# Moving part of the table row sums to ScalarE, with TensorE and VectorE work reordered around it

A Trainium2 kernel in raw Bass, reviewed for correctness before it was run.

## The reference

~~~python
import numpy as np
import jax
import jax.numpy as jnp
def _softmax(x, axis=-1):
    return jax.nn.softmax(x, axis=axis)
def _gelu(x):
    return jax.nn.gelu(x, approximate=True)
def _silu(x):
    return jax.nn.silu(x)
def _sigmoid(x):
    return jax.nn.sigmoid(x)
def _layernorm(x, axis=-1, eps=1e-05):
    m = jnp.mean(x, axis=axis, keepdims=True)
    v = jnp.var(x, axis=axis, keepdims=True)
    return (x - m) / jnp.sqrt(v + eps)
def _scatter_add(tgt, idx, src, axis=0):
    return tgt.at[idx].add(src)
def _segment_sum(src, seg, n):
    return jax.ops.segment_sum(src, seg, n)
kernel_name = 'mk_dlrm_tower_d1_rec_r8_59fab8'
def setup_inputs(seed: int=0):
    np.random.seed(seed)
    _w = jnp.asarray
    def _rec_inputs():
        import jax
        import jax.numpy as jnp
        _tk = jax.random.key(seed)
        dense_ctx = jax.random.normal(jax.random.fold_in(_tk, 190), (512, 16), jnp.float32)
        ids = jnp.stack([jax.random.randint(jax.random.fold_in(_tk, 200 + f), (512,), 0, v, jnp.int32) for f, v in enumerate([1250, 12500, 1250, 1250, 1000, 1000, 125000, 12500, 1250, 125000, 1250, 1000, 12500, 1000, 1000, 12500, 1000, 125000, 1250, 1000, 12500, 1250, 1000, 1250, 1000, 1250, 1000, 1250, 1000, 12500, 1250, 1000, 1250, 12500, 1250, 1250, 1000, 1000, 1000])], axis=1)
        tbl_0 = 0.05 * jax.random.normal(jax.random.fold_in(_tk, 500 + 0), (1250, 64), jnp.float32)
        tbl_1 = 0.05 * jax.random.normal(jax.random.fold_in(_tk, 500 + 1), (12500, 64), jnp.float32)
        tbl_2 = 0.05 * jax.random.normal(jax.random.fold_in(_tk, 500 + 2), (1250, 64), jnp.float32)
        tbl_3 = 0.05 * jax.random.normal(jax.random.fold_in(_tk, 500 + 3), (1250, 64), jnp.float32)
        tbl_4 = 0.05 * jax.random.normal(jax.random.fold_in(_tk, 500 + 4), (1000, 64), jnp.float32)
        tbl_5 = 0.05 * jax.random.normal(jax.random.fold_in(_tk, 500 + 5), (1000, 64), jnp.float32)
        tbl_6 = 0.05 * jax.random.normal(jax.random.fold_in(_tk, 500 + 6), (125000, 64), jnp.float32)
        tbl_7 = 0.05 * jax.random.normal(jax.random.fold_in(_tk, 500 + 7), (12500, 64), jnp.float32)
        tbl_8 = 0.05 * jax.random.normal(jax.random.fold_in(_tk, 500 + 8), (1250, 64), jnp.float32)
        tbl_9 = 0.05 * jax.random.normal(jax.random.fold_in(_tk, 500 + 9), (125000, 64), jnp.float32)
        tbl_10 = 0.05 * jax.random.normal(jax.random.fold_in(_tk, 500 + 10), (1250, 64), jnp.float32)
        tbl_11 = 0.05 * jax.random.normal(jax.random.fold_in(_tk, 500 + 11), (1000, 64), jnp.float32)
        tbl_12 = 0.05 * jax.random.normal(jax.random.fold_in(_tk, 500 + 12), (12500, 64), jnp.float32)
        tbl_13 = 0.05 * jax.random.normal(jax.random.fold_in(_tk, 500 + 13), (1000, 64), jnp.float32)
        tbl_14 = 0.05 * jax.random.normal(jax.random.fold_in(_tk, 500 + 14), (1000, 64), jnp.float32)
        tbl_15 = 0.05 * jax.random.normal(jax.random.fold_in(_tk, 500 + 15), (12500, 64), jnp.float32)
        tbl_16 = 0.05 * jax.random.normal(jax.random.fold_in(_tk, 500 + 16), (1000, 64), jnp.float32)
        tbl_17 = 0.05 * jax.random.normal(jax.random.fold_in(_tk, 500 + 17), (125000, 64), jnp.float32)
        tbl_18 = 0.05 * jax.random.normal(jax.random.fold_in(_tk, 500 + 18), (1250, 64), jnp.float32)
        tbl_19 = 0.05 * jax.random.normal(jax.random.fold_in(_tk, 500 + 19), (1000, 64), jnp.float32)
        tbl_20 = 0.05 * jax.random.normal(jax.random.fold_in(_tk, 500 + 20), (12500, 64), jnp.float32)
        tbl_21 = 0.05 * jax.random.normal(jax.random.fold_in(_tk, 500 + 21), (1250, 64), jnp.float32)
        tbl_22 = 0.05 * jax.random.normal(jax.random.fold_in(_tk, 500 + 22), (1000, 64), jnp.float32)
        tbl_23 = 0.05 * jax.random.normal(jax.random.fold_in(_tk, 500 + 23), (1250, 64), jnp.float32)
        tbl_24 = 0.05 * jax.random.normal(jax.random.fold_in(_tk, 500 + 24), (1000, 64), jnp.float32)
        tbl_25 = 0.05 * jax.random.normal(jax.random.fold_in(_tk, 500 + 25), (1250, 64), jnp.float32)
        tbl_26 = 0.05 * jax.random.normal(jax.random.fold_in(_tk, 500 + 26), (1000, 64), jnp.float32)
        tbl_27 = 0.05 * jax.random.normal(jax.random.fold_in(_tk, 500 + 27), (1250, 64), jnp.float32)
        tbl_28 = 0.05 * jax.random.normal(jax.random.fold_in(_tk, 500 + 28), (1000, 64), jnp.float32)
        tbl_29 = 0.05 * jax.random.normal(jax.random.fold_in(_tk, 500 + 29), (12500, 64), jnp.float32)
        tbl_30 = 0.05 * jax.random.normal(jax.random.fold_in(_tk, 500 + 30), (1250, 64), jnp.float32)
        tbl_31 = 0.05 * jax.random.normal(jax.random.fold_in(_tk, 500 + 31), (1000, 64), jnp.float32)
        tbl_32 = 0.05 * jax.random.normal(jax.random.fold_in(_tk, 500 + 32), (1250, 64), jnp.float32)
        tbl_33 = 0.05 * jax.random.normal(jax.random.fold_in(_tk, 500 + 33), (12500, 64), jnp.float32)
        tbl_34 = 0.05 * jax.random.normal(jax.random.fold_in(_tk, 500 + 34), (1250, 64), jnp.float32)
        tbl_35 = 0.05 * jax.random.normal(jax.random.fold_in(_tk, 500 + 35), (1250, 64), jnp.float32)
        tbl_36 = 0.05 * jax.random.normal(jax.random.fold_in(_tk, 500 + 36), (1000, 64), jnp.float32)
        tbl_37 = 0.05 * jax.random.normal(jax.random.fold_in(_tk, 500 + 37), (1000, 64), jnp.float32)
        tbl_38 = 0.05 * jax.random.normal(jax.random.fold_in(_tk, 500 + 38), (1000, 64), jnp.float32)
        _rk = jax.random.fold_in(_tk, 7)
        W_top1 = 0.0363456 * jax.random.normal(jax.random.fold_in(_tk, 801), (757, 512), jnp.float32)
        W_top2 = 0.0441942 * jax.random.normal(jax.random.fold_in(_tk, 802), (512, 256), jnp.float32)
        W_top3 = 0.0625 * jax.random.normal(jax.random.fold_in(_tk, 803), (256, 1), jnp.float32)
        b_top1 = jnp.zeros((512,), jnp.float32)
        b_top2 = jnp.zeros((256,), jnp.float32)
        return (dense_ctx, ids, tbl_0, tbl_1, tbl_2, tbl_3, tbl_4, tbl_5, tbl_6, tbl_7, tbl_8, tbl_9, tbl_10, tbl_11, tbl_12, tbl_13, tbl_14, tbl_15, tbl_16, tbl_17, tbl_18, tbl_19, tbl_20, tbl_21, tbl_22, tbl_23, tbl_24, tbl_25, tbl_26, tbl_27, tbl_28, tbl_29, tbl_30, tbl_31, tbl_32, tbl_33, tbl_34, tbl_35, tbl_36, tbl_37, tbl_38, W_top1, b_top1, W_top2, b_top2, W_top3)
    dense_ctx, ids, tbl_0, tbl_1, tbl_2, tbl_3, tbl_4, tbl_5, tbl_6, tbl_7, tbl_8, tbl_9, tbl_10, tbl_11, tbl_12, tbl_13, tbl_14, tbl_15, tbl_16, tbl_17, tbl_18, tbl_19, tbl_20, tbl_21, tbl_22, tbl_23, tbl_24, tbl_25, tbl_26, tbl_27, tbl_28, tbl_29, tbl_30, tbl_31, tbl_32, tbl_33, tbl_34, tbl_35, tbl_36, tbl_37, tbl_38, W_top1, b_top1, W_top2, b_top2, W_top3 = _rec_inputs()
    def _L0_rec_setup():
        import jax, jax.numpy as jnp
        import numpy as np
        NUM_FIELDS = 39
        _ROW, _COL = np.triu_indices(NUM_FIELDS, k=1)
        key = jax.random.key(seed)
        x = jax.random.normal(key, (2048, NUM_FIELDS, 64), dtype=jnp.float32)
        return {'x': x}
    _L0_rec_all = _L0_rec_setup()
    _L0_rec_in = {k: v for k, v in _L0_rec_all.items() if k in ()}
    del _L0_rec_all
    return {'dense_ctx': dense_ctx, 'ids': ids, 'tbl_0': tbl_0, 'tbl_1': tbl_1, 'tbl_2': tbl_2, 'tbl_3': tbl_3, 'tbl_4': tbl_4, 'tbl_5': tbl_5, 'tbl_6': tbl_6, 'tbl_7': tbl_7, 'tbl_8': tbl_8, 'tbl_9': tbl_9, 'tbl_10': tbl_10, 'tbl_11': tbl_11, 'tbl_12': tbl_12, 'tbl_13': tbl_13, 'tbl_14': tbl_14, 'tbl_15': tbl_15, 'tbl_16': tbl_16, 'tbl_17': tbl_17, 'tbl_18': tbl_18, 'tbl_19': tbl_19, 'tbl_20': tbl_20, 'tbl_21': tbl_21, 'tbl_22': tbl_22, 'tbl_23': tbl_23, 'tbl_24': tbl_24, 'tbl_25': tbl_25, 'tbl_26': tbl_26, 'tbl_27': tbl_27, 'tbl_28': tbl_28, 'tbl_29': tbl_29, 'tbl_30': tbl_30, 'tbl_31': tbl_31, 'tbl_32': tbl_32, 'tbl_33': tbl_33, 'tbl_34': tbl_34, 'tbl_35': tbl_35, 'tbl_36': tbl_36, 'tbl_37': tbl_37, 'tbl_38': tbl_38, 'W_top1': W_top1, 'b_top1': b_top1, 'W_top2': W_top2, 'b_top2': b_top2, 'W_top3': W_top3}
def reference(dense_ctx, ids, tbl_0, tbl_1, tbl_2, tbl_3, tbl_4, tbl_5, tbl_6, tbl_7, tbl_8, tbl_9, tbl_10, tbl_11, tbl_12, tbl_13, tbl_14, tbl_15, tbl_16, tbl_17, tbl_18, tbl_19, tbl_20, tbl_21, tbl_22, tbl_23, tbl_24, tbl_25, tbl_26, tbl_27, tbl_28, tbl_29, tbl_30, tbl_31, tbl_32, tbl_33, tbl_34, tbl_35, tbl_36, tbl_37, tbl_38, W_top1, b_top1, W_top2, b_top2, W_top3):
    import jax
    import jax.numpy as jnp
    def _L0_rec_ref(x):
        import jax, jax.numpy as jnp
        import numpy as np
        NUM_FIELDS = 39
        _ROW, _COL = np.triu_indices(NUM_FIELDS, k=1)
        s = jnp.sum(x, axis=-1)
        return s[:, _ROW] * s[:, _COL]
    e = jnp.stack([tbl_0[ids[:, 0]], tbl_1[ids[:, 1]], tbl_2[ids[:, 2]], tbl_3[ids[:, 3]], tbl_4[ids[:, 4]], tbl_5[ids[:, 5]], tbl_6[ids[:, 6]], tbl_7[ids[:, 7]], tbl_8[ids[:, 8]], tbl_9[ids[:, 9]], tbl_10[ids[:, 10]], tbl_11[ids[:, 11]], tbl_12[ids[:, 12]], tbl_13[ids[:, 13]], tbl_14[ids[:, 14]], tbl_15[ids[:, 15]], tbl_16[ids[:, 16]], tbl_17[ids[:, 17]], tbl_18[ids[:, 18]], tbl_19[ids[:, 19]], tbl_20[ids[:, 20]], tbl_21[ids[:, 21]], tbl_22[ids[:, 22]], tbl_23[ids[:, 23]], tbl_24[ids[:, 24]], tbl_25[ids[:, 25]], tbl_26[ids[:, 26]], tbl_27[ids[:, 27]], tbl_28[ids[:, 28]], tbl_29[ids[:, 29]], tbl_30[ids[:, 30]], tbl_31[ids[:, 31]], tbl_32[ids[:, 32]], tbl_33[ids[:, 33]], tbl_34[ids[:, 34]], tbl_35[ids[:, 35]], tbl_36[ids[:, 36]], tbl_37[ids[:, 37]], tbl_38[ids[:, 38]]], axis=1)
    z = _L0_rec_ref(e)
    z = z.reshape(z.shape[0], -1)
    h = jnp.concatenate([z, dense_ctx], axis=1)
    h = jnp.maximum(h @ W_top1 + b_top1, 0.0)
    h = jnp.maximum(h @ W_top2 + b_top2, 0.0)
    y = h @ W_top3
    return y
_drawn_inputs = setup_inputs
def setup_inputs(seed=0):
    import zlib
    import numpy as np
    out = dict(_drawn_inputs(seed))
    spreads = {'b_top1': (0.0, 0.1), 'b_top2': (0.0, 0.1)}
    factors = {}
    for name, (base, spread) in spreads.items():
        noise = np.random.default_rng([zlib.crc32(name.encode()), seed]).standard_normal(out[name].shape)
        drawn = base * np.exp(spread * noise) if base else spread * noise
        out[name] = jnp.asarray(drawn.astype(out[name].dtype))
    for name, factor in factors.items():
        out[name] = (out[name] * factor).astype(out[name].dtype)
    return out
~~~

## The kernel before

This version passed the check below.

~~~python
from contextlib import ExitStack
import numpy as np
import concourse.bass as bass
from concourse import mybir
P = 128
BATCH, NUM_FIELDS, DIM, DENSE = 512, 39, 64, 16
HIDDEN1, HIDDEN2 = 512, 256
TILES = BATCH // P
SPLIT = 3
SET = 32
BLOCKS = {0: 10, 1: 98, 2: 10, 3: 10, 4: 8, 5: 8, 6: 977, 7: 98, 8: 10, 9: 977, 10: 10, 11: 8, 12: 98,
          13: 8, 14: 8, 15: 98, 16: 8, 17: 977, 18: 10, 19: 8, 20: 98, 21: 10, 22: 8, 23: 10, 24: 8,
          25: 10, 26: 8, 27: 10, 28: 8, 29: 98, 30: 10, 31: 8, 32: 10, 33: 98, 34: 10, 35: 10, 36: 8,
          37: 8, 38: 8}
WIDE, NARROW = 10, 8
SMALL = [f for f in range(NUM_FIELDS) if BLOCKS[f] == NARROW] + [f for f in range(NUM_FIELDS) if BLOCKS[f] == WIDE]
LARGE = [f for f in range(NUM_FIELDS) if BLOCKS[f] > WIDE]
NS, NL = len(SMALL), len(LARGE)
GROUPS = [(0, 5, NARROW), (5, 5, NARROW), (10, 5, NARROW), (15, 4, WIDE), (19, 4, WIDE), (23, 3, WIDE), (26, 3, WIDE)]
FIRST_BLOCK = [sum(n * b for _, n, b in GROUPS[:g]) for g in range(len(GROUPS) + 1)]
ALL_BLOCKS = FIRST_BLOCK[-1]
SET_START = [0, 10, 19, NS]
PLACE = {}
for _i, _f in enumerate(SMALL):
    _s = max(s for s in range(3) if SET_START[s] <= _i)
    PLACE[_f] = SET * _s + SPLIT * (_i - SET_START[_s])
for _i, _f in enumerate(LARGE):
    PLACE[_f] = SET * 3 + SPLIT * _i
CHUNK_PAIRS = [105, 128, 128, 128, 128, 124]
CHUNK_ROWS = [CHUNK_PAIRS[0] + DENSE + 1] + CHUNK_PAIRS[1:]
CHUNKS = len(CHUNK_PAIRS)
def chunks_of_pairs():
    small = {f: n for n, f in enumerate(SMALL)}
    late = [GROUPS[g][0] for g in (3, 4, 5, 6)]
    both_small, one_large = [[] for _ in range(5)], [[] for _ in range(5)]
    for i in range(NUM_FIELDS):
        for j in range(i + 1, NUM_FIELDS):
            stage = sum(max(small.get(i, -1), small.get(j, -1)) >= n for n in late)
            (both_small if i in small and j in small else one_large)[stage].append((i, j))
    middle = both_small[1] + both_small[2]
    queue = (both_small[0] + middle[:128] + one_large[0] + one_large[1] + one_large[2] + middle[128:]
             + both_small[3] + one_large[3] + both_small[4] + one_large[4])
    assert len(queue) == sum(CHUNK_PAIRS) == NUM_FIELDS * (NUM_FIELDS - 1) // 2
    return [queue[sum(CHUNK_PAIRS[:c]):sum(CHUNK_PAIRS[:c + 1])] for c in range(CHUNKS)]
QUADS = -(-NS // 2)
HALF_SUMMED, HALF_WIDTH = (1, 2), 8
STEPS = [((0,), 0, 4), ((2,), 0, 2), ((1,), 0, 4), ((3,), 0, 2), ((2, 3), 2, 3), ((4,), 0, 3), ((5,), 0, 3),
         ((2, 3, 4, 5), 3, 4)]
EARLY = 3
TURNS = [(0, 64, 0, 4), (96, 128, 0, 2), (0, 96, 0, 4), (96, 128, 2, 3), (64, 96, 0, 4), (64, 96, 0, 4),
         (96, 128, 3, 4)]
def build(nc, ids, tables, large, consts, selectors, quad_w, w1, w2, dense_t, out):
    fp32, bf16, i32 = mybir.dt.float32, mybir.dt.bfloat16, mybir.dt.int32
    ALU, ACT, AX = mybir.AluOpType, mybir.ActivationFunctionType, mybir.AxisListType
    with ExitStack() as ctx:
        def sb(name, shape, dt):
            return ctx.enter_context(nc.sbuf_tensor(name, shape, dt))
        def sem(name):
            return ctx.enter_context(nc.semaphore(name))
        n_ids = TILES * NS
        ids_sb = sb("ids_sb", [P, TILES * NL + 2 * n_ids], i32)
        gather_ids = ids_sb[:, 0:TILES * NL]
        block_ids = ids_sb[:, TILES * NL:TILES * NL + n_ids]
        flat_ids = ids_sb[:, TILES * NL + n_ids:]
        block_of = sb("block_of", [P, n_ids], i32)
        row_of = sb("row_of", [P, n_ids], i32)
        row_sq = sb("row_sq", [P, n_ids], i32)
        row_sq_digit = sb("row_sq_digit", [P, 2, n_ids], i32)
        digits = sb("digits", [P, 3, n_ids], bf16)
        query = sb("query", [3, NS * BATCH], bf16)
        quad_w_sb = sb("quad_w_sb", [3, P], bf16)
        consts_sb = sb("consts_sb", [P, 1 + WIDE + 4 + P], fp32)
        one_minus_sq = consts_sb[:, 0:1]
        block_iota = consts_sb[:, 1:1 + WIDE]
        b2_sb = consts_sb[:, 1 + WIDE:3 + WIDE]
        w3_sb = consts_sb[:, 3 + WIDE:5 + WIDE]
        ident_f = consts_sb[:, 5 + WIDE:]
        sel_sb = sb("sel_sb", [P, 2 * CHUNKS + 1, P], bf16)
        ident = sel_sb[:, 2 * CHUNKS, :]
        tables_sb = sb("tables_sb", [P, ALL_BLOCKS, DIM], fp32)
        gathered = sb("gathered", [P, TILES, NL, DIM], fp32)
        row_sums = sb("row_sums", [P, ALL_BLOCKS], fp32)
        row_rest = sb("row_rest", [P, ALL_BLOCKS], fp32)
        row_parts = sb("row_parts", [P, SPLIT * ALL_BLOCKS], bf16)
        large_sums = sb("large_sums", [P, TILES, NL], fp32)
        large_rest = sb("large_rest", [P, TILES, NL], fp32)
        onehot = sb("onehot", [P, NS, BATCH], bf16)
        mask = sb("mask", [P, TILES * ALL_BLOCKS], bf16)
        masked = sb("masked", [P, 2, 512], fp32)
        parts = sb("parts", [P, TILES, P], bf16)
        parts_t = sb("parts_t", [P, BATCH], bf16)
        zeros = sb("zeros", [P, 512], bf16)
        left = sb("left", [P, 2, 512], fp32)
        z = sb("z", [P, CHUNKS, BATCH], fp32)
        w1_sb = sb("w1_sb", [P, CHUNKS, HIDDEN1], fp32)
        w2_sb = sb("w2_sb", [P, HIDDEN1 // P, HIDDEN2], fp32)
        h1 = sb("h1", [P, HIDDEN1 // P, BATCH], fp32)
        h2 = sb("h2", [P, HIDDEN2 // P, BATCH], fp32)
        warm = sb("warm", [P, 1], fp32)
        y = sb("y", [1, BATCH], fp32)
        h1_ps = ctx.enter_context(nc.psum_tensor("h1_ps", [P, HIDDEN1 // P, 512], fp32))
        pair_ps = ctx.enter_context(nc.psum_tensor("pair_ps", [P, 2, 512], fp32))
        look_ps = ctx.enter_context(nc.psum_tensor("look_ps", [P, 512], fp32))
        turn_ps = ctx.enter_context(nc.psum_tensor("turn_ps", [P, 512], fp32))
        turn_bf = [ps.bitcast(bf16) for ps in [turn_ps[:, :]] * (len(TURNS) - 1) + [pair_ps[:, 0, :]]]
        def half_ps(g):
            return pair_ps[:, g % 2, 0:2 * GROUPS[g][2] * HALF_WIDTH].rearrange("p (c w) -> p c w", w=HALF_WIDTH)
        def quad_banks(u):
            return h1_ps[:, 2 * (u % 2):2 * (u % 2) + 2, :]
        h2_ps = [look_ps, turn_ps]
        y_ps = pair_ps[0:1, 1, :]
        ids_loaded = sem("ids_loaded")
        consts_loaded = sem("consts_loaded")
        quad_w_loaded = sem("quad_w_loaded")
        sel_loaded = sem("sel_loaded")
        tables_loaded = [[sem(f"tables_loaded_{g}_{half}") for half in range(2)] for g in range(len(GROUPS))]
        w1_loaded = [sem(f"w1_loaded_{n}") for n in range(4)]
        w2_loaded = sem("w2_loaded")
        dense_loaded = sem("dense_loaded")
        query_loaded = sem("query_loaded")
        rows_gathered = [sem(f"rows_gathered_{t}") for t in range(TILES)]
        out_stored = sem("out_stored")
        warmup_ready = sem("warmup_ready")
        zeros_set = sem("zeros_set")
        dve_steps = sem("dve_steps")
        digits_ready = sem("digits_ready")
        quads_ready = sem("quads_ready")
        half_summed = sem("half_summed")
        rows_summed = sem("rows_summed")
        onehots_ready = sem("onehots_ready")
        row_parts_ready = sem("row_parts_ready")
        lookups_ready = sem("lookups_ready")
        lookups_masked = sem("lookups_masked")
        small_parts_ready = sem("small_parts_ready")
        large_parts_ready = sem("large_parts_ready")
        turned = sem("turned")
        parts_t_ready = sem("parts_t_ready")
        pairs_selected = sem("pairs_selected")
        left_copied = sem("left_copied")
        z_ready = sem("z_ready")
        layer1_done = sem("layer1_done")
        h1_ready_act = sem("h1_ready_act")
        h1_ready_dve = sem("h1_ready_dve")
        layer2_done = sem("layer2_done")
        h2_ready_act = sem("h2_ready_act")
        h2_ready_dve = sem("h2_ready_dve")
        layer3_done = sem("layer3_done")
        y_ready = sem("y_ready")
        block = ctx.enter_context(nc.Block())
        @block.sync
        def _(sp):
            sp.dma_start(ids_sb[:, :], ids).then_inc(ids_loaded, 16)
            issued = []
            def load(dst, src, loaded):
                if len(issued) >= 2:
                    sp.wait_ge(issued[-2], 16)
                sp.dma_start(dst, src).then_inc(loaded, 16)
                issued.append(loaded)
            def load_tables(g):
                (_, count, blocks), a = GROUPS[g], FIRST_BLOCK[g]
                middle = a + count // 2 * blocks
                for n, part in enumerate((slice(a, middle), slice(middle, FIRST_BLOCK[g + 1]))):
                    load(tables_sb[:, part, :], tables[:, part, :], tables_loaded[g][n])
            def load_w1(n, first, end):
                load(w1_sb[:, first:end, :], w1[:, first:end, :], w1_loaded[n])
            load_tables(0)
            sp.wait_ge(digits_ready, 1)
            for k in range(3):
                sp.dma_start(query[k:k + 1, :].rearrange("k (p n) -> k p n", p=P), digits[:, k, :])\
                  .then_inc(query_loaded, 16)
            load_tables(1)
            load_tables(2)
            load_tables(3)
            load(sel_sb[:, :, :], selectors, sel_loaded)
            load(z[CHUNK_PAIRS[0]:CHUNK_ROWS[0], 0, :], dense_t, dense_loaded)
            load_w1(0, 0, 1)
            load_tables(4)
            load_w1(1, 1, 3)
            load_tables(5)
            load_tables(6)
            load_w1(2, 3, 4)
            load_w1(3, 4, 6)
            load(w2_sb[:, :, :], w2, w2_loaded)
            sp.wait_ge(y_ready, 2)
            sp.dma_start(out.rearrange("b a -> a b"), y[:, :]).then_inc(out_stored, 16)
            sp.wait_ge(out_stored, 16)
        @block.gpsimd
        def _(pool):
            pool.memset(zeros[:, :], 0.0).then_inc(warmup_ready, 1)
            pool.memset(parts[:, :, :], 0.0).then_inc(zeros_set, 1)
            pool.memset(parts_t[:, :], 0.0).then_inc(zeros_set, 1)
            pool.wait_ge(ids_loaded, 16)
            for t in range(TILES):
                for n in range(NL):
                    k = t * NL + n
                    pool.indirect_dma_start(
                        out=gathered[:, t, n, :], out_offset=None, in_=large[n],
                        in_offset=bass.IndirectOffsetOnAxis(ap=gather_ids[:, k:k + 1], axis=0))\
                        .then_inc(rows_gathered[t], 16)
        @block.scalar
        def _(act):
            act.dma_start(consts_sb[:, :], consts).then_inc(consts_loaded, 16)
            act.dma_start(quad_w_sb[:, :], quad_w).then_inc(quad_w_loaded, 16)
            act.wait_ge(consts_loaded, 16)
            nc.scalar.activation(warm[:, :], one_minus_sq, ACT.Relu)
            def make_onehots(first, end):
                for u in range(first, end):
                    fields = min(2, NS - 2 * u)
                    act.wait_ge(quads_ready, u + 1)
                    nc.scalar.activation(onehot[:, 2 * u:2 * u + fields, :], quad_banks(u)[:, 0:fields, :], ACT.Relu,
                                         bias=one_minus_sq).then_inc(onehots_ready, 1)
            def copy_turn(n):
                c0, c1, t0, t1 = TURNS[n]
                act.wait_ge(turned, n + 1)
                if n == 0:
                    act.wait_ge(zeros_set, 2)
                nc.scalar.activation(parts_t[c0:c1, t0 * P:t1 * P], turn_bf[n][c0:c1, t0 * P:t1 * P],
                                     ACT.Copy)\
                  .then_inc(parts_t_ready, 1)
            def copy_left(n):
                chunks, t0, t1 = STEPS[n]
                width = len(chunks) * (t1 - t0) * P
                act.wait_ge(pairs_selected, n + 1)
                if n >= 2:
                    act.wait_ge(z_ready, n - 1)
                nc.scalar.activation(left[:, n % 2, 0:width], pair_ps[:, 0, 0:width], ACT.Copy)\
                  .then_inc(left_copied, 1)
            def relu1(n, t0, t1):
                act.wait_ge(layer1_done, n + 1)
                nc.scalar.activation(h1[:, 0:2, t0 * P:t1 * P], h1_ps[:, 0:2, t0 * P:t1 * P], ACT.Relu)\
                  .then_inc(h1_ready_act, 1)
            def relu2(n, t0, t1):
                act.wait_ge(layer2_done, 2 * n + 1)
                nc.scalar.activation(h2[:, 0, t0 * P:t1 * P], h2_ps[0][:, t0 * P:t1 * P], ACT.Relu,
                                     bias=b2_sb[:, 0:1]).then_inc(h2_ready_act, 1)
            make_onehots(0, 12)
            copy_turn(0)
            make_onehots(12, 13)
            copy_left(0)
            make_onehots(13, QUADS)
            copy_turn(1)
            copy_left(1)
            copy_turn(2)
            copy_left(2)
            copy_left(3)
            copy_turn(3)
            copy_left(4)
            copy_turn(4)
            copy_left(5)
            copy_turn(5)
            copy_left(6)
            copy_turn(6)
            relu1(0, 0, EARLY)
            copy_left(7)
            relu2(0, 0, EARLY)
            relu1(1, EARLY, TILES)
            relu2(1, EARLY, TILES)
        @block.tensor
        def _(pe):
            def quads(first, end, warm=2):
                for u in range(first, end):
                    if u >= 2:
                        pe.wait_ge(onehots_ready, u - 1)
                    for f in range(2 * u, min(2 * u + 2, NS)):
                        last = nc.tensor.matmul(quad_banks(u)[:, f % 2, :], quad_w_sb[:, :],
                                                query[:, f * BATCH:(f + 1) * BATCH], start=True, stop=True)
                    last.then_inc(quads_ready, 1)
                    keep_warm(warm)
            def half_sum(g):
                b = FIRST_BLOCK[g + 1]
                a = b - 2 * GROUPS[g][2]
                pe.wait_ge(tables_loaded[g][0], 16)
                pe.wait_ge(tables_loaded[g][1], 16)
                for k in range(DIM // HALF_WIDTH):
                    last = nc.tensor.matmul(half_ps(g), ident_f,
                                            tables_sb[:, a:b, k * HALF_WIDTH:(k + 1) * HALF_WIDTH],
                                            start=(k == 0), stop=(k == DIM // HALF_WIDTH - 1))
                last.then_inc(half_summed, 1)
            def keep_warm(n, bank=turn_ps):
                for _ in range(n):
                    nc.tensor.matmul(bank[:, :], zeros[:, 0:P], zeros[:, :], start=True, stop=True)
            def lookups(g):
                first, count, blocks = GROUPS[g]
                n = SPLIT * blocks
                pe.wait_ge(row_parts_ready, g + 1)
                pe.wait_ge(onehots_ready, (first + count + 1) // 2)
                if g >= 1:
                    pe.wait_ge(lookups_masked, g)
                for t in range(TILES):
                    for f in range(count):
                        at = (t * count + f) * n
                        src = SPLIT * FIRST_BLOCK[g] + f * n
                        last = nc.tensor.matmul(look_ps[:, at:at + n], onehot[:, first + f, t * P:(t + 1) * P],
                                                row_parts[:, src:src + n], start=True, stop=True)
                last.then_inc(lookups_ready, 1)
            def turn(n):
                c0, c1, t0, t1 = TURNS[n]
                for t in range(t0, t1):
                    last = nc.tensor.transpose(turn_bf[n][c0:c1, t * P:(t + 1) * P], parts[:, t, c0:c1], ident)
                last.then_inc(turned, 1)
            def select(n):
                chunks, t0, t1 = STEPS[n]
                w = (t1 - t0) * P
                rows = {0: 64, 2: 96}.get(n, P)
                if n >= 1:
                    pe.wait_ge(z_ready, n)
                for side in range(2):
                    for i, c in enumerate(chunks):
                        last = nc.tensor.matmul(pair_ps[:, side, i * w:(i + 1) * w], sel_sb[0:rows, 2 * c + side, :],
                                                parts_t[0:rows, t0 * P:t1 * P], start=True, stop=True)
                last.then_inc(pairs_selected, 1)
            def layer1(n, between=lambda m: None):
                chunks, t0, t1 = STEPS[n]
                pe.wait_ge(z_ready, n + 1)
                for c in chunks:
                    rows = CHUNK_ROWS[c]
                    for m in range(HIDDEN1 // P):
                        last = nc.tensor.matmul(h1_ps[:, m, t0 * P:t1 * P], w1_sb[0:rows, c, m * P:(m + 1) * P],
                                                z[0:rows, c, t0 * P:t1 * P], start=(n == 0), stop=(c == CHUNKS - 1),
                                                skip_group_check=True)
                        between(m)
                if CHUNKS - 1 in chunks:
                    last.then_inc(layer1_done, 1)
            def layer2(n, t0, t1):
                pe.wait_ge(h1_ready_act, n + 1)
                for m in range(HIDDEN2 // P):
                    for k in range(HIDDEN1 // P):
                        if m == 0 and k == 2:
                            pe.wait_ge(h1_ready_dve, n + 1)
                        last = nc.tensor.matmul(h2_ps[m][:, t0 * P:t1 * P], w2_sb[:, k, m * P:(m + 1) * P],
                                                h1[:, k, t0 * P:t1 * P], start=(k == 0), stop=(k == HIDDEN1 // P - 1))
                    last.then_inc(layer2_done, 1)
            def layer3(n, t0, t1):
                for k in range(HIDDEN2 // P):
                    pe.wait_ge(h2_ready_act if k == 0 else h2_ready_dve, n + 1)
                    last = nc.tensor.matmul(y_ps[:, t0 * P:t1 * P], w3_sb[:, k:k + 1],
                                            h2[:, k, t0 * P:t1 * P], start=(k == 0), stop=(k == HIDDEN2 // P - 1))
                last.then_inc(layer3_done, 1)
            pe.wait_ge(warmup_ready, 1)
            keep_warm(20)
            pe.wait_ge(quad_w_loaded, 16)
            pe.wait_ge(query_loaded, 3 * 16)
            quads(0, 5)
            lookups(0)
            half_sum(1)
            quads(5, 8)
            lookups(1)
            half_sum(2)
            quads(8, 10)
            keep_warm(5)
            lookups(2)
            quads(10, 12)
            lookups(3)
            pe.wait_ge(sel_loaded, 16)
            pe.wait_ge(small_parts_ready, 3)
            turn(0)
            quads(12, 13, 0)
            pe.wait_ge(rows_summed, 2)
            pe.wait_ge(parts_t_ready, 1)
            select(0)
            quads(13, QUADS, 2)
            pe.wait_ge(large_parts_ready, 2)
            turn(1)
            pe.wait_ge(onehots_ready, QUADS)
            keep_warm(4, h1_ps[:, 3, :])
            pe.wait_ge(parts_t_ready, 2)
            select(1)
            pe.wait_ge(w1_loaded[0], 16)
            pe.wait_ge(dense_loaded, 16)
            layer1(0, lambda m: m == 2 and lookups(4))
            pe.wait_ge(small_parts_ready, 5)
            turn(2)
            pe.wait_ge(parts_t_ready, 3)
            select(2)
            pe.wait_ge(w1_loaded[1], 16)
            layer1(1)
            select(3)
            layer1(2)
            lookups(5)
            pe.wait_ge(large_parts_ready, 3)
            turn(3)
            pe.wait_ge(parts_t_ready, 4)
            select(4)
            pe.wait_ge(w1_loaded[2], 16)
            layer1(3)
            pe.wait_ge(small_parts_ready, 6)
            turn(4)
            pe.wait_ge(parts_t_ready, 5)
            select(5)
            layer1(4)
            lookups(6)
            pe.wait_ge(w1_loaded[3], 16)
            layer1(5)
            pe.wait_ge(small_parts_ready, 7)
            turn(5)
            pe.wait_ge(parts_t_ready, 6)
            select(6)
            keep_warm(3)
            layer1(6)
            pe.wait_ge(large_parts_ready, 4)
            turn(6)
            pe.wait_ge(parts_t_ready, 7)
            select(7)
            pe.wait_ge(w2_loaded, 16)
            layer2(0, 0, EARLY)
            layer1(7)
            layer3(0, 0, EARLY)
            layer2(1, EARLY, TILES)
            pe.wait_ge(y_ready, 1)
            layer3(1, EARLY, TILES)
        @block.vector
        def _(dve):
            chain = [0]
            def link(instruction):
                chain[0] += 1
                instruction.then_inc(dve_steps, 1)
                dve.wait_ge(dve_steps, chain[0])
            def split(total, rest, hi, mid, lo, done, between=(lambda: None, lambda: None)):
                nc.vector.tensor_copy(hi, total).then_inc(dve_steps, 1)
                chain[0] += 1
                after_hi = chain[0]
                between[0]()
                dve.wait_ge(dve_steps, after_hi)
                nc.vector.tensor_tensor(rest, total, hi, ALU.subtract).then_inc(dve_steps, 1)
                chain[0] += 1
                after_rest = chain[0]
                between[1]()
                dve.wait_ge(dve_steps, after_rest)
                link(nc.vector.tensor_copy(mid, rest))
                nc.vector.tensor_tensor(lo, rest, mid, ALU.subtract).then_inc(done, 1)
            def sum_rows(g, half):
                (_, count, blocks), a, b = GROUPS[g], FIRST_BLOCK[g], FIRST_BLOCK[g + 1]
                middle = a + count // 2 * blocks
                first, end = ((a, middle), (middle, b - 2 * blocks if g in HALF_SUMMED else b))[half]
                dve.wait_ge(tables_loaded[g][half], 16)
                nc.vector.tensor_reduce(row_sums[:, first:end], tables_sb[:, first:end, :], op=ALU.add, axis=AX.X)\
                  .then_inc(dve_steps, 1)
                chain[0] += 1
            def sum_halves(g):
                b = FIRST_BLOCK[g + 1]
                dve.wait_ge(half_summed, g)
                nc.vector.tensor_reduce(row_sums[:, b - 2 * GROUPS[g][2]:b], half_ps(g), op=ALU.add, axis=AX.X)\
                  .then_inc(rows_summed, 1)
                dve.wait_ge(rows_summed, g)
            def split_rows(g, between=(lambda: None, lambda: None)):
                _, count, blocks = GROUPS[g]
                a, b = FIRST_BLOCK[g], FIRST_BLOCK[g + 1]
                dve.wait_ge(dve_steps, chain[0])
                by_part = row_parts[:, SPLIT * a:SPLIT * b].rearrange("p (f s c) -> p f s c", s=SPLIT, c=blocks)
                split(row_sums[:, a:b].rearrange("p (f c) -> p f c", c=blocks),
                      row_rest[:, a:b].rearrange("p (f c) -> p f c", c=blocks),
                      by_part[:, :, 0, :], by_part[:, :, 1, :], by_part[:, :, 2, :], row_parts_ready, between)
            def keep_block(g):
                _, count, blocks = GROUPS[g]
                n = TILES * count
                keep = mask[:, TILES * FIRST_BLOCK[g]:TILES * FIRST_BLOCK[g + 1]].rearrange("p (n c) -> p n c", c=blocks)
                dve.wait_ge(lookups_ready, g + 1)
                nc.vector.tensor_tensor(
                    masked[:, g % 2, 0:n * SPLIT * blocks].rearrange("p (n s c) -> p n s c", s=SPLIT, c=blocks),
                    look_ps[:, 0:n * SPLIT * blocks].rearrange("p (n s c) -> p n s c", s=SPLIT, c=blocks),
                    keep.unsqueeze(2).to_broadcast([P, n, SPLIT, blocks]), ALU.mult).then_inc(lookups_masked, 1)
            def sum_blocks(g):
                first, count, blocks = GROUPS[g]
                place = PLACE[SMALL[first]]
                dve.wait_ge(lookups_masked, g + 1)
                if g in (3, 5, 6):
                    dve.wait_ge(turned, {3: 1, 5: 3, 6: 5}[g])
                with nc.allow_low_precision(reason="a sum of one bfloat16 value and zeros is exact"):
                    nc.vector.tensor_reduce(
                        parts[:, :, place:place + SPLIT * count],
                        masked[:, g % 2, 0:TILES * count * SPLIT * blocks]
                        .rearrange("p (t m c) -> p t m c", t=TILES, c=blocks),
                        op=ALU.add, axis=AX.X).then_inc(small_parts_ready, 1)
            def large_parts(t):
                dve.wait_ge(rows_gathered[t], NL * 16)
                link(nc.vector.tensor_reduce(large_sums[:, t, :], gathered[:, t, :, :], op=ALU.add, axis=AX.X))
                by_part = parts[:, t, 3 * SET:3 * SET + SPLIT * NL].rearrange("p (f s) -> p f s", s=SPLIT)
                split(large_sums[:, t, :], large_rest[:, t, :], by_part[:, :, 0], by_part[:, :, 1], by_part[:, :, 2],
                      large_parts_ready)
            def multiply_pairs(n):
                chunks, t0, t1 = STEPS[n]
                w = (t1 - t0) * P
                rows = min(CHUNK_PAIRS[c] for c in chunks) if len(chunks) == 1 else P
                cols = slice(0, len(chunks) * w)
                dve.wait_ge(left_copied, n + 1)
                nc.vector.tensor_tensor(
                    z[0:rows, chunks[0]:chunks[0] + len(chunks), t0 * P:t1 * P],
                    pair_ps[0:rows, 1, cols].rearrange("p (c w) -> p c w", w=w),
                    left[0:rows, n % 2, cols].rearrange("p (c w) -> p c w", w=w), ALU.mult).then_inc(z_ready, 1)
            def relu1(n, t0, t1):
                dve.wait_ge(layer1_done, n + 1)
                nc.vector.tensor_scalar(h1[:, 2:4, t0 * P:t1 * P], h1_ps[:, 2:4, t0 * P:t1 * P], 0.0, None, ALU.max)\
                  .then_inc(h1_ready_dve, 1)
            def relu2(n, t0, t1):
                dve.wait_ge(layer2_done, 2 * n + 2)
                nc.vector.tensor_scalar(h2[:, 1, t0 * P:t1 * P], h2_ps[1][:, t0 * P:t1 * P], b2_sb[:, 1:2], 0.0,
                                        ALU.add, ALU.max).then_inc(h2_ready_dve, 1)
            def copy_y(n, t0, t1):
                dve.wait_ge(layer3_done, n + 1)
                nc.vector.tensor_copy(y[:, t0 * P:t1 * P], y_ps[:, t0 * P:t1 * P]).then_inc(y_ready, 1)
            dve.wait_ge(ids_loaded, 16)
            link(nc.vector.tensor_scalar(row_of[:, :], flat_ids, P - 1, None, ALU.bitwise_and))
            nc.vector.tensor_copy(digits[:, 2, :], row_of[:, :])
            link(nc.vector.tensor_tensor(row_sq[:, :], row_of[:, :], row_of[:, :], ALU.mult))
            nc.vector.tensor_scalar(row_sq_digit[:, 0, :], row_sq[:, :], 7, None, ALU.logical_shift_right)
            link(nc.vector.tensor_scalar(row_sq_digit[:, 1, :], row_sq[:, :], P - 1, None, ALU.bitwise_and))
            nc.vector.tensor_copy(digits[:, 0:2, :], row_sq_digit[:, :, :]).then_inc(digits_ready, 1)
            link(nc.vector.tensor_scalar(block_of[:, :], block_ids, 7, None, ALU.logical_shift_right))
            dve.wait_ge(consts_loaded, 16)
            for g0, g1 in ((0, 3), (3, len(GROUPS))):
                a, b, blocks = GROUPS[g0][0], GROUPS[g1 - 1][0] + GROUPS[g1 - 1][1], GROUPS[g0][2]
                n = TILES * (b - a)
                at = TILES * FIRST_BLOCK[g0]
                link(nc.vector.tensor_tensor(
                    mask[:, at:at + n * blocks].rearrange("p (n c) -> p n c", c=blocks),
                    block_of[:, TILES * a:TILES * b].unsqueeze(2).to_broadcast([P, n, blocks]),
                    block_iota[:, 0:blocks].unsqueeze(1).to_broadcast([P, n, blocks]), ALU.is_equal))
            dve.wait_ge(zeros_set, 2)
            sum_rows(0, 0)
            sum_rows(0, 1)
            split_rows(0)
            sum_rows(1, 0)
            sum_rows(1, 1)
            keep_block(0)
            sum_blocks(0)
            sum_rows(2, 0)
            sum_halves(1)
            split_rows(1)
            sum_rows(2, 1)
            large_parts(0)
            keep_block(1)
            sum_blocks(1)
            sum_rows(3, 0)
            sum_halves(2)
            split_rows(2)
            sum_rows(3, 1)
            split_rows(3, (lambda: keep_block(2), lambda: sum_blocks(2)))
            large_parts(1)
            sum_rows(4, 0)
            multiply_pairs(0)
            sum_rows(4, 1)
            split_rows(4, (lambda: keep_block(3), lambda: sum_blocks(3)))
            multiply_pairs(1)
            sum_rows(5, 0)
            sum_rows(5, 1)
            split_rows(5, (lambda: keep_block(4), lambda: sum_blocks(4)))
            sum_rows(6, 0)
            multiply_pairs(2)
            sum_rows(6, 1)
            large_parts(2)
            split_rows(6, (lambda: keep_block(5), lambda: sum_blocks(5)))
            multiply_pairs(3)
            multiply_pairs(4)
            multiply_pairs(5)
            keep_block(6)
            sum_blocks(6)
            multiply_pairs(6)
            large_parts(3)
            relu1(0, 0, EARLY)
            multiply_pairs(7)
            relu2(0, 0, EARLY)
            relu1(1, EARLY, TILES)
            copy_y(0, 0, EARLY)
            relu2(1, EARLY, TILES)
            copy_y(1, EARLY, TILES)
def kernel(**inputs):
    import ml_dtypes
    import concourse.bacc as bacc
    from concourse.bass_utils import run_bass_kernel_spmd
    a = {k: np.asarray(v) for k, v in inputs.items()}
    for f in range(NUM_FIELDS):
        assert -(-a[f"tbl_{f}"].shape[0] // P) == BLOCKS[f]
    ids = a["ids"]
    by_tile = ids.reshape(TILES, P, NUM_FIELDS).transpose(1, 0, 2)
    ids_all = np.concatenate(
        [by_tile[:, :, LARGE].reshape(P, -1)]
        + [by_tile[:, :, SMALL[s:s + n]].reshape(P, -1) for s, n, _ in GROUPS]
        + [np.ascontiguousarray(ids[:, SMALL].T).reshape(P, -1)], axis=1)
    def blocked(f):
        rows = a[f"tbl_{f}"]
        padded = np.zeros((BLOCKS[f] * P, DIM), rows.dtype)
        padded[:rows.shape[0]] = rows
        return padded.reshape(BLOCKS[f], P, DIM).transpose(1, 0, 2)
    tables = np.concatenate([blocked(f) for f in SMALL], axis=1)
    chunks = chunks_of_pairs()
    number = {}
    for i in range(NUM_FIELDS):
        for j in range(i + 1, NUM_FIELDS):
            number[i, j] = len(number)
    w1 = np.zeros((P, CHUNKS, HIDDEN1), np.float32)
    selectors = np.zeros((P, 2 * CHUNKS + 1, P), ml_dtypes.bfloat16)
    for c, pairs in enumerate(chunks):
        w1[:len(pairs), c] = a["W_top1"][[number[p] for p in pairs]]
        for r, pair in enumerate(pairs):
            for side in range(2):
                selectors[PLACE[pair[side]]:PLACE[pair[side]] + SPLIT, 2 * c + side, r] = 1
    selectors[:, 2 * CHUNKS] = np.eye(P)
    w1[CHUNK_PAIRS[0]:CHUNK_ROWS[0] - 1, 0] = a["W_top1"][len(number):]
    w1[CHUNK_ROWS[0] - 1, 0] = a["b_top1"]
    dense_t = np.concatenate([a["dense_ctx"].T, np.ones((1, BATCH), np.float32)])
    w2 = a["W_top2"].reshape(HIDDEN1 // P, P, HIDDEN2).transpose(1, 0, 2)
    q = np.arange(P)
    consts = np.concatenate([(1 - q * q)[:, None], np.tile(np.arange(WIDE), (P, 1)),
                             a["b_top2"].reshape(-1, P).T, a["W_top3"].reshape(-1, P).T, np.eye(P)],
                            axis=1).astype(np.float32)
    quad_w = np.stack([np.full(P, -128), np.full(P, -1), 2 * q]).astype(ml_dtypes.bfloat16)
    arrays = {"ids": ids_all, "tables": tables}
    arrays.update({f"large_{f}": a[f"tbl_{f}"] for f in LARGE})
    arrays.update(consts=consts, selectors=selectors, quad_w=quad_w, w1=w1, w2=w2, dense_t=dense_t)
    arrays = {k: np.ascontiguousarray(v) for k, v in arrays.items()}
    nc = bacc.Bacc("TRN2", target_bir_lowering=False, num_devices=1)
    ap = {k: nc.dram_tensor(k, v.shape, mybir.dt.from_np(v.dtype), kind="ExternalInput").ap()
          for k, v in arrays.items()}
    out = nc.dram_tensor("out", (BATCH, 1), mybir.dt.float32, kind="ExternalOutput").ap()
    build(nc, ap["ids"], ap["tables"], [ap[f"large_{f}"] for f in LARGE], ap["consts"], ap["selectors"],
          ap["quad_w"], ap["w1"], ap["w2"], ap["dense_t"], out)
    result = run_bass_kernel_spmd(nc, [arrays], core_ids=[0])
    return result.results[0]["out"]
~~~

## The change

The change takes some row-sum work off VectorE. ScalarE sums the last two fields of group 5 and the last field of group 6, using `ACT.Copy` with `accum_out` into the same `row_sums` columns, and a new semaphore lets `split_rows` wait for them. Filler matmuls around `turn(2)` keep TensorE's clock up. `lookups(5)` moves inside `layer1(2)` and `multiply_pairs(3)` moves ahead of `large_parts(2)`, so that each engine's next input is ready earlier.

~~~diff
--- before.py
+++ after.py
@@ -43,8 +43,9 @@
     assert len(queue) == sum(CHUNK_PAIRS) == NUM_FIELDS * (NUM_FIELDS - 1) // 2
     return [queue[sum(CHUNK_PAIRS[:c]):sum(CHUNK_PAIRS[:c + 1])] for c in range(CHUNKS)]
 QUADS = -(-NS // 2)
 HALF_SUMMED, HALF_WIDTH = (1, 2), 8
+ACT_SUMMED = {5: 2, 6: 1}
 STEPS = [((0,), 0, 4), ((2,), 0, 2), ((1,), 0, 4), ((3,), 0, 2), ((2, 3), 2, 3), ((4,), 0, 3), ((5,), 0, 3),
          ((2, 3, 4, 5), 3, 4)]
 EARLY = 3
 TURNS = [(0, 64, 0, 4), (96, 128, 0, 2), (0, 96, 0, 4), (96, 128, 2, 3), (64, 96, 0, 4), (64, 96, 0, 4),
@@ -95,8 +96,9 @@
         w1_sb = sb("w1_sb", [P, CHUNKS, HIDDEN1], fp32)
         w2_sb = sb("w2_sb", [P, HIDDEN1 // P, HIDDEN2], fp32)
         h1 = sb("h1", [P, HIDDEN1 // P, BATCH], fp32)
         h2 = sb("h2", [P, HIDDEN2 // P, BATCH], fp32)
+        row_copy = sb("row_copy", [P, DIM], fp32)
         warm = sb("warm", [P, 1], fp32)
         y = sb("y", [1, BATCH], fp32)
         h1_ps = ctx.enter_context(nc.psum_tensor("h1_ps", [P, HIDDEN1 // P, 512], fp32))
         pair_ps = ctx.enter_context(nc.psum_tensor("pair_ps", [P, 2, 512], fp32))
@@ -126,8 +128,9 @@
         digits_ready = sem("digits_ready")
         quads_ready = sem("quads_ready")
         half_summed = sem("half_summed")
         rows_summed = sem("rows_summed")
+        rows_summed_act = sem("rows_summed_act")
         onehots_ready = sem("onehots_ready")
         row_parts_ready = sem("row_parts_ready")
         lookups_ready = sem("lookups_ready")
         lookups_masked = sem("lookups_masked")
@@ -208,8 +211,16 @@
                     fields = min(2, NS - 2 * u)
                     act.wait_ge(quads_ready, u + 1)
                     nc.scalar.activation(onehot[:, 2 * u:2 * u + fields, :], quad_banks(u)[:, 0:fields, :], ACT.Relu,
                                          bias=one_minus_sq).then_inc(onehots_ready, 1)
+            def sum_field_rows(g):
+                act.wait_ge(tables_loaded[g][1], 16)
+                blocks, b = GROUPS[g][2], FIRST_BLOCK[g + 1]
+                for f in range(ACT_SUMMED[g]):
+                    for c in range(b - (f + 1) * blocks, b - f * blocks):
+                        last = nc.scalar.activation(row_copy[:, :], tables_sb[:, c, :], ACT.Copy,
+                                                    accum_out=row_sums[:, c:c + 1])
+                    last.then_inc(rows_summed_act, 1)
             def copy_turn(n):
                 c0, c1, t0, t1 = TURNS[n]
                 act.wait_ge(turned, n + 1)
                 if n == 0:
@@ -239,11 +250,13 @@
             copy_left(0)
             make_onehots(13, QUADS)
             copy_turn(1)
             copy_left(1)
+            sum_field_rows(5)
             copy_turn(2)
             copy_left(2)
             copy_left(3)
+            sum_field_rows(6)
             copy_turn(3)
             copy_left(4)
             copy_turn(4)
             copy_left(5)
@@ -367,17 +380,18 @@
             select(1)
             pe.wait_ge(w1_loaded[0], 16)
             pe.wait_ge(dense_loaded, 16)
             layer1(0, lambda m: m == 2 and lookups(4))
+            keep_warm(3)
             pe.wait_ge(small_parts_ready, 5)
             turn(2)
+            keep_warm(3, pair_ps[:, 0, :])
             pe.wait_ge(parts_t_ready, 3)
             select(2)
             pe.wait_ge(w1_loaded[1], 16)
             layer1(1)
             select(3)
-            layer1(2)
-            lookups(5)
+            layer1(2, lambda m: m == 1 and lookups(5))
             pe.wait_ge(large_parts_ready, 3)
             turn(3)
             pe.wait_ge(parts_t_ready, 4)
             select(4)
@@ -430,9 +444,12 @@
                 nc.vector.tensor_tensor(lo, rest, mid, ALU.subtract).then_inc(done, 1)
             def sum_rows(g, half):
                 (_, count, blocks), a, b = GROUPS[g], FIRST_BLOCK[g], FIRST_BLOCK[g + 1]
                 middle = a + count // 2 * blocks
-                first, end = ((a, middle), (middle, b - 2 * blocks if g in HALF_SUMMED else b))[half]
+                others = 2 if g in HALF_SUMMED else ACT_SUMMED.get(g, 0)
+                first, end = ((a, middle), (middle, b - others * blocks))[half]
+                if first == end:
+                    return
                 dve.wait_ge(tables_loaded[g][half], 16)
                 nc.vector.tensor_reduce(row_sums[:, first:end], tables_sb[:, first:end, :], op=ALU.add, axis=AX.X)\
                   .then_inc(dve_steps, 1)
                 chain[0] += 1
@@ -445,8 +462,10 @@
             def split_rows(g, between=(lambda: None, lambda: None)):
                 _, count, blocks = GROUPS[g]
                 a, b = FIRST_BLOCK[g], FIRST_BLOCK[g + 1]
                 dve.wait_ge(dve_steps, chain[0])
+                if g in ACT_SUMMED:
+                    dve.wait_ge(rows_summed_act, sum(n for h, n in ACT_SUMMED.items() if h <= g))
                 by_part = row_parts[:, SPLIT * a:SPLIT * b].rearrange("p (f s c) -> p f s c", s=SPLIT, c=blocks)
                 split(row_sums[:, a:b].rearrange("p (f c) -> p f c", c=blocks),
                       row_rest[:, a:b].rearrange("p (f c) -> p f c", c=blocks),
                       by_part[:, :, 0, :], by_part[:, :, 1, :], by_part[:, :, 2, :], row_parts_ready, between)
@@ -546,11 +565,11 @@
             split_rows(5, (lambda: keep_block(4), lambda: sum_blocks(4)))
             sum_rows(6, 0)
             multiply_pairs(2)
             sum_rows(6, 1)
+            multiply_pairs(3)
             large_parts(2)
             split_rows(6, (lambda: keep_block(5), lambda: sum_blocks(5)))
-            multiply_pairs(3)
             multiply_pairs(4)
             multiply_pairs(5)
             keep_block(6)
             sum_blocks(6)
~~~

## The check

The check is the build for the chip, then a run in the instruction-level simulator with its race detector on. The run must end, and the outputs must be finite and agree with the reference within bounds. The ways it can end:

A. it passes
B. a data race: two accesses to the same memory (SBUF, PSUM or DRAM) that nothing orders, a PSUM bank conflict among them
C. a semaphore race: a wait that different increments can meet, or an increment or clear that is not ordered with a wait and can change what the wait sees
D. deadlock or hang: instructions wait on each other for ever, whether the build finds the cycle, the simulator stops, or the run times out
E. NaN or inf turns up in an output or on the way
F. wrong values: finite, but they differ from the reference by more than the check allows
G. a read of memory that was never written or still holds another tile's data, or an access out of bounds
H. the build refuses the kernel: no space, an operand or instruction that the hardware rules do not allow, or a check of the builder such as low-precision accumulation
I. the chip stops the program with an error

## The review, before the run

**Coverage of `row_sums`.** Group 5 is `(23, 3, WIDE)`, so b = a+30 and middle = a+10.
- With `others` = 2, half 1 on VectorE is (a+10, a+10), and `if first == end: return` skips it without counting a step in `chain`. ScalarE writes b-10..b and then b-20..b-10, which is exactly a+10..a+30.
- In group 6, VectorE takes a..a+20 and ScalarE takes a+20..a+30.
- No column is missed or written twice.
- All ScalarE columns lie at or past `middle`, so `act.wait_ge(tables_loaded[g][1], 16)` is the right load to wait for.

**`rows_summed_act`.** Group 5 gives two increments and group 6 one. `split_rows(5)` waits for 2 and `split_rows(6)` for 3. All increments come from ScalarE in program order, so the third cannot stand in for an earlier one. The increment sits on the last of ten activations. The kernel already relies on such in-order completion: `digits[:, 2, :]` is covered only by a later `digits_ready`.

**Filler on `turn_ps`.** Its earlier readers are `copy_turn(0)` and `copy_turn(1)`. TensorE passed `pe.wait_ge(parts_t_ready, 2)` before `select(1)`, so both have finished. `turn(2)` follows on the same engine.

**Filler on `pair_ps[:, 0, :]`.** This is the sharpest ordering question. `copy_left(1)` reads that bank, and the filler precedes the `z_ready` wait inside `select(2)`.
- The order comes from `pe.wait_ge(small_parts_ready, 5)`. The fifth increment is `sum_blocks(4)`, issued on VectorE after `multiply_pairs(1)`.
- `multiply_pairs(1)` waited for `left_copied` ≥ 2, so `copy_left(1)` is complete.
- `select(2)` then overwrites the bank with `start=True`, after the filler on the same engine.

**Deadlock, ScalarE and VectorE.** `split_rows(5)` holds back `sum_blocks(4)`, hence `turn(2)` and `copy_turn(2)`. ScalarE runs `sum_field_rows(5)` before `copy_turn(2)`, and it needs only a DMA. `sum_field_rows(6)` follows `copy_left(3)`, which needs `select(3)` and so `z_ready` 3. `multiply_pairs(2)` supplies that before `split_rows(6)`. There is no cycle.

**Deadlock, moved work.**
- `multiply_pairs(3)` needs `copy_left(3)` and `select(3)`. Neither depends on `large_parts(2)` or `split_rows(6)`. It is still the fourth `z_ready` increment.
- `lookups(5)` inside `layer1(2)` needs `row_parts_ready` 6 and `lookups_masked` 5. Both are produced inside `split_rows(5)`, before `multiply_pairs(2)`, which `layer1(2)` already requires.
- `STEPS[2]` has one chunk, so the callback fires once. It writes only `look_ps`, as `lookups(4)` already did inside `layer1(0)`.

**Reuse of other buffers.**
- `left` slots are still guarded by `z_ready` n-1.
- `sum_blocks(5)` still waits for `turned` 3 before it overwrites columns that `turn(2)` reads.
- `masked` slot 1 is rewritten by `keep_block(5)` after VectorE has waited for later instructions than `sum_blocks(3)`.

**Space.** SBUF comes to about 205,000 bytes per partition with `row_copy`. The Trainium skill's SBUF page gives about 208 KiB usable, so it fits. One more semaphore makes under 60.

**Numerics.** `Copy` into fp32 with an fp32 accumulator changes only the order of a 64-term sum. `Copy` is already used without a bias. Each column has its own `accum_out`; the code relies on each instruction starting its sum afresh.

**Least trusted place.** `row_copy[:, :]` is written by thirty activations, with no wait between those of one group. Nothing reads it, and the writes come from one in-order engine, so the result cannot depend on it. A detector that demanded a semaphore for same-engine write-after-write would object. TensorE fillers already overwrite one bank repeatedly without waits, but that is another engine. A second, smaller doubt is how `accum_out` is built, and whether the increment covers the accumulator write.

Chances: A 79%, B 10%, C 1%, D 2%, E 1%, F 3%, G 1%, H 3%, I 0%.

Forecast: A

## The result

The version failed with a data race.

~~~text
RaceCondition: Single-core race (core 0)
WRITE(row_copy) without proper synchronization with prior op WRITE(row_copy) which is Activation instruction #23, but this WRITE is only synchronized with Activation instructions through #21.
Prior Instruction I-272 : ACT Activation wait:S[tables_loaded_5_1]>=16 out=[dt.float32@row_copy_set:[[64, 128], [1, 64]], dt.float32@row_sums_set+220:[[260, 128], [1, 1]]] in=[dt.float32@tables_sb_set+14080:[[16640, 128], [1, 64]], 0, 1, 0] func=ActivationFunctionType.Copy 
Current Instruction I-273 : ACT Activation out=[dt.float32@row_copy_set:[[64, 128], [1, 64]], dt.float32@row_sums_set+221:[[260, 128], [1, 1]]] in=[dt.float32@tables_sb_set+14144:[[16640, 128], [1, 64]], 0, 1, 0] func=ActivationFunctionType.Copy 
~~~

## The repair

A later version passed the same check. Against the failing version:

~~~diff
--- before.py
+++ after.py
@@ -97,7 +97,6 @@
         w2_sb = sb("w2_sb", [P, HIDDEN1 // P, HIDDEN2], fp32)
         h1 = sb("h1", [P, HIDDEN1 // P, BATCH], fp32)
         h2 = sb("h2", [P, HIDDEN2 // P, BATCH], fp32)
-        row_copy = sb("row_copy", [P, DIM], fp32)
         warm = sb("warm", [P, 1], fp32)
         y = sb("y", [1, BATCH], fp32)
         h1_ps = ctx.enter_context(nc.psum_tensor("h1_ps", [P, HIDDEN1 // P, 512], fp32))
@@ -217,7 +216,7 @@
                 blocks, b = GROUPS[g][2], FIRST_BLOCK[g + 1]
                 for f in range(ACT_SUMMED[g]):
                     for c in range(b - (f + 1) * blocks, b - f * blocks):
-                        last = nc.scalar.activation(row_copy[:, :], tables_sb[:, c, :], ACT.Copy,
+                        last = nc.scalar.activation(tables_sb[:, c, :], tables_sb[:, c, :], ACT.Copy,
                                                     accum_out=row_sums[:, c:c + 1])
                     last.then_inc(rows_summed_act, 1)
             def copy_turn(n):
~~~

## Which parts matter

Each of these was run through the same check:

- only the part of the repair at lines 220 to 220 (from `last = nc.scalar.activation(row_copy[:, :], tables_sb[:, c, :], ACT.Co`) of the failing version: passed the check

## Why

**The fault.** The faulty lines are in `sum_field_rows`. The `c` loop issues `nc.scalar.activation(row_copy[:, :], tables_sb[:, c, :], ACT.Copy,` with `accum_out=row_sums[:, c:c + 1])`. The accumulator column moves with `c`, but the main output does not: every trip writes all of `row_copy`. The only wait is `act.wait_ge(tables_loaded[g][1], 16)`, once before the loops. The only increment, `last.then_inc(rows_summed_act, 1)`, comes after ten activations, and only VectorE waits on it.

**The trip.** Group 5 begins at block 3·40 + 2·40 = 200 and ends at 230. With f = 0 the loop runs c = 220 to 229. The tool's prior instruction writes `row_sums_set+220` and reads `tables_sb_set+14080`, and 14080 = 220·64, so it is the first trip. The current one has +221 and 14144 = 221·64, so it is the second. The first carries the table wait; the second carries none. The first increments nothing, so no wait placed before the second could have covered it. Both write `row_copy`, and the detector does not take ScalarE's issue order as ordering two writes.

The message says ScalarE is ordered only through #21, while the prior write is #23. If the two DMA starts at the head of the ScalarE block are counted, #23 is this first activation, #22 is `copy_left(1)` and #21 is `copy_turn(1)`. `copy_left(1)` waited for `pairs_selected` 2, which TensorE reaches after `pe.wait_ge(parts_t_ready, 2)`, and that proves `copy_turn(1)` complete. The numbering rule itself is not shown.

**Extent.** By the code, the same gap stands between all neighbours within a group: 19 pairs in group 5 and 9 in group 6. The two groups are ordered with each other. `copy_turn(2)` waits for `turn(2)`, which waits for `small_parts_ready` 5, and that is reached inside `split_rows(5)` after its wait for `rows_summed_act` 2. The run stopped at the first pair, so the others are not run.

**The repair.** The changed activation writes `tables_sb[:, c, :]` in place of `row_copy[:, :]`. Each `c` is visited once, so no two of these thirty activations share an output any more. This removes the conflicting accesses rather than hiding them. The new output is safe:
- `tables_loaded[g][1]` has been waited for, and the columns lie in that half.
- `sum_rows` stops at `b - others * blocks`, so VectorE does not read them.
- `half_sum` reads groups 1 and 2 only.
- The copy is fp32 to fp32 over the bytes that the same instruction reads.

The run with only the line at 220 changed passed, so that line alone removes the failure. Deleting `row_copy` only frees its space.

**Other parts of the change.** The repair leaves the fillers, the moved `lookups(5)`, the moved `multiply_pairs(3)` and the `rows_summed_act` counts as they were, and it passes. None of them is at fault in this check.

**Not settled.** The evidence does not show whether a wait on ScalarE between trips would also have passed, nor why the detector accepts unwaited overwrites by TensorE in `keep_warm`.

## On a chip

Probably only the checker objects: `row_copy` is never read, so whichever write lands last changes no result. The Trainium skill's ScalarE page ("Activation LUTs") reports that back-to-back activations overlap by about 93 ns, so two of them can be in flight together; it does not say that their writes can land out of order. The same missing wait could matter where a later instruction reads the buffer. No chip run is shown.

## The review in hindsight

The review named the cause but chose another letter. Under "Least trusted place" it pointed at `row_copy[:, :]`, counted thirty activations with no wait between those of one group, and said a detector that demanded a semaphore "would object". It then gave B 10% and forecast A.

The sentence that the forecast rested on is: "Nothing reads it, and the writes come from one in-order engine, so the result cannot depend on it." That answers whether the values can change. The check also runs a race detector, which judges whether accesses are ordered. The review raised that question but let the answer about values carry the forecast; it did not establish that issue order on ScalarE counts as ordering.

The passing kernel offered no ScalarE precedent for that, though the waits below also serve other hazards and do not by themselves show what the detector demands. Every other ScalarE overwrite has a wait chain behind it, for example:
- `copy_left` has `if n >= 2:` and `act.wait_ge(z_ready, n - 1)` before it reuses a `left` slot.
- `copy_turn(2)` rewrites partitions that `copy_turn(0)` wrote, but its `turned` wait follows TensorE's wait for `parts_t_ready` 1.

Neither precedent in the review settles the question. The `digits` case was used, rightly, for the increment on the last of ten activations: it shows that a later increment covers an earlier instruction for another waiter, not that two writes are ordered. The review itself set the TensorE fillers aside as another engine.

## What to carry to other kernels

When a reduction moves to an instruction that must also write a full-size output, check where that throwaway output goes. A scratch buffer shared by successive unwaited ScalarE instructions was reported here as a write-after-write race, though nothing reads it. One way out is to give each instruction its own output, such as its own input where nothing else uses those bytes, as here; check every other access to that output before doing so. Judge a race by what orders the two accesses, not by whether the result can change.
